# A change to a kernel

A Trainium2 kernel in Tile. Each change is traced through the code before it is run; then its result is given, and at the end why.

## The inputs

From the reference program:

~~~python
kernel_name = 'mk_decoder_preln_d1_seqx_r4_4b78f9'
~~~

The reference program's inputs, by name, type and shape:

~~~text
x: float32 [4, 512, 512]
ctx_1024: float32 [4, 512, 256]
L0_attn_w_qkv: float32 [1536, 512]
L0_attn_w_out: float32 [512, 512]
L0_attn_b_out: float32 [512]
L0_xattn_Wq: float32 [128, 256]
L0_xattn_bq: float32 [128]
L0_xattn_Wk: float32 [128, 256]
L0_xattn_bk: float32 [128]
L0_ffn_Wg: float32 [8, 512, 512]
L0_ffn_Wu: float32 [8, 512, 512]
L0_ffn_Wd: float32 [8, 512, 512]
L0_ffn_Ga: float32 [2, 512, 64]
L0_ffn_Gb: float32 [2, 64, 512]
L0_ffn_Ua: float32 [2, 512, 64]
L0_ffn_Ub: float32 [2, 64, 512]
L0_ffn_Da: float32 [2, 512, 64]
L0_ffn_Db: float32 [2, 64, 512]
L0_ffn_Wr: float32 [512, 8]
L0_ffn_temperature: float32 [1]
~~~

## The kernel

This version passes the check below. Parts that the changes do not touch are left out, as marked.

~~~python
import math
from contextlib import ExitStack
import concourse.bass as bass
import concourse.tile as tile
from concourse import mybir
from concourse.bass import ds, ts
from concourse.masks import make_identity
from concourse._compat import with_exitstack
F32 = mybir.dt.float32
F32R = mybir.dt.float32r
F16 = mybir.dt.float16
BF16 = mybir.dt.bfloat16
# ... lines 13 to 17 left out
PSUM = bass.MemoryType.PSUM
DRAM = bass.MemoryType.DRAM
XN_ACT = True
MAX_DEBT = 2000.0
LEAD = 14
X_FIRST = True
LOAD = 6
PITCH = (1900.0, 1900.0, 1900.0, 1700.0)
# ... lines 26 to 43 stand in the diff
FIRST = 3
SECOND = 2
JOBS = 1
VT = 2 * TILES
TABLE = {
    "upto": P,
    "upto_tile": P,
    "before_tile": P,
# ... lines 52 to 63 left out
def tile_decoder_layer(
    ctx: ExitStack,
# ... lines 66 to 75 left out
    Wg: bass.AP,
    Wu: bass.AP,
    Wd: bass.AP,
    GaT: bass.AP,
    Gb: bass.AP,
    UaT: bass.AP,
    Ub: bass.AP,
    DaT: bass.AP,
    Db: bass.AP,
# ... lines 85 to 88 left out
):
    nc = tc.nc
    B, S, D = x.shape
    C = ctxT.shape[1]
    E = Wg.shape[0]
    NL, R, _ = GaT.shape
    NT = S // P
    ND = D // P
    NC = C // P
    NB = S // P
    HD = 32
    H = D // HD
# ... lines 101 to 103 left out
    const = ctx.enter_context(tc.tile_pool(name="const", bufs=1))
    dram = ctx.enter_context(tc.tile_pool(name="dram", bufs=1, space=DRAM))
    xin = x.rearrange("b (i p) d -> b p i d", p=P)
    xout = out.rearrange("b (i p) d -> b p i d", p=P)
    rows_d = dram.tile([B * S, D + E], F32, name="rows_d")
    aT_d = [dram.tile([P, 2, NT, S], F32R, name=f"aT_d{b}") for b in range(B)]
    w_d = [dram.tile([P, 2, D], F32R, name=f"w_d{n}") for n in range(4 * ND)]
    def dma(dst, src):
# ... lines 112 to 118 stand in the diff
    def spend(moving):
        n = math.prod(moving.shape[1:])
        least = 25.0 if mybir.dt.size(moving.dtype) == 2 else 107.0
# ... lines 122 to 134 stand in the diff
            mh, ml = mov(c)
            matmul(pm, sh, mh, start=(c == chunks[0]), stop=False)
            matmul(pm, sh, ml, start=False, stop=False)
            matmul(pm, sl, mh, start=False, stop=(c == chunks[-1]))
            if c != chunks[-1]:
                yield MID
    def run(steps):
        for _ in steps:
            pass
# ... lines 144 to 149 left out
    before = const.tile([P, E, E], F32, name="before")
# ... lines 151 to 155 left out
    bo_sb = const.tile([P, D], F32, name="bo_sb")
    wr_raw = const.tile([P, ND, E], F32, name="wr_raw")
    itemp = const.tile([P, 1], F32, name="itemp")
    def constants():
        dma(bq_sb, bq)
        dma(bk_sb, bk)
        dma(bo_sb, b_out.to_broadcast([P, D]))
        dma(wr_raw, Wr.rearrange("(c p) e -> p c e", p=P))
        dma(itemp, temperature.to_broadcast([P, 1]))
        nc.vector.reciprocal(itemp, itemp)
    chosen = const.tile([P, E, B * NT], BF16, name="chosen")
# ... lines 167 to 169 left out
    tails = ctx.enter_context(ExitStack())
    xrp = tails.enter_context(tc.tile_pool(name="xrp", bufs=1, side="right"))
    half = tails.enter_context(tc.tile_pool(name="half", bufs=2, side="right"))
    tiles = tails.enter_context(tc.tile_pool(name="tiles", bufs=4, side="right"))
    wo = tails.enter_context(tc.tile_pool(name="wo", bufs=4, side="right"))
    work = tails.enter_context(tc.tile_pool(name="work", bufs=3, side="right"))
    stat = tails.enter_context(tc.tile_pool(name="stat", bufs=4, side="right"))
    rt = tails.enter_context(tc.tile_pool(name="rt", bufs=1, side="right"))
    ps_m = tails.enter_context(tc.tile_pool(name="ps_m", bufs=2, space=PSUM, side="right"))
    def pm_tile(name):
        return ps_m.tile([P, 512], F32, tag="pm", name=f"pm_{name}")
    def pair(name, pool):
        return tuple(pool.tile([P, 4, 512], F32R, tag="half", name=f"{name}_{w}") for w in "hl")
    def raw_tile(name):
        return work.tile([P, 512], F32, tag="raw", name=name)
    pm = pm_tile("warm")
    for _ in range(WARM):
        nc.tensor.matmul(pm, warm[:, 0:P], warm, start=True, stop=True)
    xr = {}
    def normed(rows, name):
# ... lines 190 to 192 left out
        st = new([6], "bn")
        mv = new([2], "mv")
        for k, (src, _) in enumerate(rows):
            nc.vector.bn_stats(st[:, k], src)
            nc.vector.bn_aggr(mv[:, k], st[:, k])
# ... lines 198 to 205 left out
        for k, (src, dst) in enumerate(rows):
            scale, bias = t[:, k : k + 1], nm[:, k : k + 1]
            if k % 4 < 2:
                nc.scalar.activation(dst, src, AF.Identity, bias=bias, scale=scale)
            else:
                nc.vector.tensor_scalar(dst, src, scale, bias, ALU.mult, ALU.add)
    def transposed(src, hi, lo, name, chunks=range(ND), psum=pm_tile):
        n = len(chunks)
        pt = psum(f"t{name}")[:, 0 : n * P].rearrange("p (c k) -> p c k", c=n)
        for k, c in enumerate(chunks):
            transpose(pt[:, k, :], src[:, ts(c, P)], ident)
        split_hi(hi, pt)
        split_lo(lo, pt, hi)
    def transposed_tile(src, name):
        t = tiles.tile([P, 2, ND, P], F32R, tag="tile", name=name)
        transposed(src, t[:, 0], t[:, 1], name)
        return t
    def idle(count):
        for _ in range(count):
            yield None
    def router(b, logits):
# ... lines 227 to 231 left out
        nc.vector.tensor_scalar(inh, logits, itemp, -80.0, ALU.mult, ALU.max)
# ... lines 233 to 239 left out
        nc.vector.tensor_scalar(dist, inh, GOLDEN_CENTER, None, ALU.subtract)
# ... lines 241 to 266 left out
        nc.vector.tensor_tensor(
            chosen[:, :, ds(b * NT, NT)],
# ... lines 269 to 284 left out
        dma(rows_d[ds(b * S, S), D : D + E].rearrange("(i p) e -> p i e", p=P), wz)
    current_tails = set()
    projected = set()
    def tail(b):
        shared = {"routed": 0}
        current_tails.update(range(NT))
        split = (range(ND),) if b < B - 1 else (range(ND - 1), range(ND - 1, ND))
        def load():
            shared["logits"] = rt.tile([P, NT, E], F32, tag="logits", name=f"logits_{b}")
            xr[b] = xrp.tile([P, NT, D], F32, tag="xr", name=f"xr{b}")
            tc.keep_in_program_order(dma(xr[b], xin[b]))
            for i in range(NT):
                nc.gpsimd.tensor_tensor(xr[b][:, i, :], xr[b][:, i, :], bo_sb, ALU.add)
            w = [wo.tile([P, 2, D], F32R, tag="wo", name=f"wo{c}_{b}") for c in range(ND)]
            for c in range(ND):
                dma(w[c], w_d[3 * ND + c])
            shared["w"] = w
            aT = pair(f"aTr_{b}", half)
            for k in range(2):
                dma(aT[k], aT_d[b][:, k])
            shared["aT"] = aT
            for i in range(NT):
                shared["o", i] = tiles.tile([P, 2, ND, P], F32R, tag="tile", name=f"oT_{b}_{i}")
        def turn(i, chunks):
            o, t = os_[b][:, i, :, :].rearrange("p h d -> p (h d)"), shared["o", i]
            hi, lo = (t[:, k, ds(chunks[0], len(chunks)), :] for k in range(2))
            transposed(o, hi, lo, f"o_{b}_{i}_{chunks[0]}", chunks)
# ... lines 312 to 316 left out
        def project(i, chunks):
            w, t = shared["w"], shared["o", i]
# ... lines 319 to 321 left out
        def most():
# ... lines 323 to 330 left out
            shared["most"] = True
        def begin():
# ... lines 333 to 335 left out
            for i in range(NT):
                turn(i, split[-1])
                shared[i] = True
                yield
        def chain(i):
            while i not in shared:
                yield clock[0] + 300.0
            aT = shared["aT"]
            row = xr[b][:, i, :]
            def norm(name):
                xn = raw_tile(f"xn{name}")
                normed([(row, xn)], name)
# ... lines 348 to 356 stand in the diff
            yield from pause(EVICTED)
            yield from product(
# ... lines 359 to 367 stand in the diff
                transpose(pt[:, ts(c, P)], xn[:, ts(c, P)], ident)
            xt = work.tile([P, D], F32, tag="xt", name=f"xtf_{b}_{i}", bufs=2)
            nc.scalar.copy(xt, pt)
            yield
            yield from pause(EVICTED)
            pm = pm_tile(f"lg_{b}_{i}")
            for c in range(ND):
                matmul(
                    pm[:, 0:E],
                    xt[:, ts(c, P)],
                    wr_raw[:, c, :],
                    start=(c == 0),
                    stop=(c == ND - 1),
                )
# ... lines 382 to 388 stand in the diff
        return rest if len(split) == 1 else (most(), rest)
    flat = out.rearrange("b s d -> (b s) d")
    ident_of = const.tile([P, E, FIRST + SECOND], I32, name="ident_of")
    held = const.tile([P, E], F32, name="held")
    def slot_tables(pool, name):
        whole = pool.tile([P, sum(TABLE.values())], F32, name=f"tables{name}")
        dma(whole, tables_in)
        tb, at = {}, 0
# ... lines 397 to 401 left out
        for n, k in enumerate(list(TABLE)[0:4]):
            tb[k] = counting[:, ts(n, P)]
        return tb
    class Slots:
        def __init__(self, pool, psum, tb, name):
            self.pool, self.psum, self.tb, self.name = pool, psum, tb, name
        def new(self, shape, dtype, tag, bufs=1):
            self.number = getattr(self, "number", 0) + 1
            return self.pool.tile(
                [P, *shape], dtype, tag=tag, name=f"{tag}{self.name}_{self.number}", bufs=bufs
            )
        def counts(self):
            new, tb = self.new, self.tb
            pm = self.psum(f"counts{self.name}")
            matmul(
                pm[:, 0:P],
                chosen.rearrange("p e a -> p (e a)"),
                tb["upto"],
                start=True,
                stop=True,
            )
            total = new([P], BF16, "total")
            nc.vector.tensor_copy(total, pm[:, P - 1 : P].to_broadcast([P, P]))
            local = new([P], F32, "local")
            nc.scalar.copy(local, pm[:, 0:P])
            yield
            yield from pause(EVICTED)
            pm = self.psum(f"bases{self.name}")
            matmul(pm[:, 0:P], total, tb["upto_tile"], start=True, stop=True)
            matmul(
                pm[:, P : P + 1], tb["before_tile"], total[:, 0:1], start=True, stop=True
            )
            matmul(pm[:, P + 1 : P + 2], tb["same"], total[:, 0:1], start=True, stop=True)
            ends = self.ends = new([E, VT + 1], F32, "ends")
            nc.gpsimd.memset(ends[:, :, 0:1], -1.0)
            first, others = ends[:, :, 1 : TILES + 1], ends[:, :, TILES + 1 : VT + 1]
            nc.vector.tensor_copy(first, pm[:, 0:P].rearrange("p (e a) -> p e a", e=E))
            base = new([2], F32, "base")
            nc.scalar.copy(base, pm[:, P : P + 2])
            nc.vector.tensor_tensor(
                others, tb["end"].rearrange("p (e a) -> p e a", e=E), first, ALU.subtract
            )
            nc.vector.tensor_tensor(
                others,
                others,
                ends[:, :, TILES : TILES + 1].to_broadcast([P, E, TILES]),
                ALU.add,
            )
            self.count = ends[:, :, TILES]
            upto = [new([P], F32, f"upto{w}") for w in range(2)]
            nc.vector.tensor_scalar(upto[0], local, base[:, 0:1], None, ALU.add)
            nc.vector.scalar_tensor_tensor(
                upto[1], tb["number"], base[:, 1:2], upto[0], ALU.add, ALU.subtract
            )
            self.upto = upto
            yield
        def part(self, k0, n, first=None):
            new = self.new
            slot = self.slot = new([n, E], F32, "slot")
            col = self.tb["slot"][:, ds(k0, n)].unsqueeze(2).to_broadcast([P, n, E])
            if first is None:
# ... lines 463 to 475 left out
            for w in range(2):
                at = w * TILES
                nc.vector.tensor_tensor(
# ... lines 479 to 481 left out
                    ALU.subtract,
# ... lines 483 to 485 left out
            for k in range(n):
                pm = self.psum(f"hot{self.name}_{k0}_{k}").bitcast(F32R)
                for w in range(2):
                    transpose(
                        pm[:, ts(w, P)], hot[:, k, w].rearrange("p e a -> p (e a)"), identr
                    )
                t = new([2 * P], F32R, "hotT", bufs=n)
                nc.scalar.copy(t, pm[:, 0 : 2 * P].bitcast(F32))
                self.hots.append(t)
# ... lines 495 to 497 left out
            second = new([n, E], F32, "second")
            nc.vector.tensor_scalar(
                second, tile_of, float(TILES), -float(TILES * P), ALU.is_ge, ALU.mult
            )
            nc.vector.scalar_tensor_tensor(
                tile_of, tile_of, float(P), second, ALU.mult, ALU.add
            )
        def experts(self, e, at):
            new, slot = self.new, self.slot
            n = len(self.hots)
            own = [new([2, P], F32R, f"own{w}", bufs=2) for w in range(2)]
            for w in range(2):
                nc.vector.tensor_tensor(
                    own[w],
                    self.upto[w].unsqueeze(1).to_broadcast([P, 2, P]),
                    self.tb["expert"][:, ds(e, 2)].unsqueeze(2).to_broadcast([P, 2, P]),
                    ALU.mult,
                )
            yield from pause(EVICTED)
            before = new([n, 2], F32, "before", bufs=2)
            for k in range(0, n, 2):
                m = min(2, n - k)
                pm = self.psum(f"upto{self.name}_{e}_{at}_{k}")
                pm = pm.rearrange("p (k e t) -> p k e t", k=2, e=2)
                for q in range(m):
                    for w in range(2):
                        matmul(
                            pm[:, q].rearrange("p e t -> p (e t)"),
                            self.hots[k + q][:, ts(w, P)],
                            own[w].rearrange("p e t -> p (e t)"),
                            start=(w == 0),
                            stop=(w == 1),
                        )
                le = new([2, 2, P], BF16, "le", bufs=2)
                nc.vector.tensor_tensor(
                    le[:, 0:m],
                    pm[:, 0:m],
                    slot[:, ds(k, m), ds(e, 2)].unsqueeze(3).to_broadcast([P, m, 2, P]),
                    ALU.is_le,
                )
                nc.vector.tensor_reduce(before[:, ds(k, m), :], le[:, 0:m], AX.X, ALU.add)
                yield
            nc.vector.tensor_tensor(before, before, self.tile_of[:, :, ds(e, 2)], ALU.add)
            nc.vector.tensor_copy(
                ident_of[:, ds(e, 2), ds(at, n)], before.rearrange("p k e -> p e k")
            )
    def first_lists(pool):
        s = Slots(pool, pm_tile, slot_tables(pool, "1"), "1")
        yield from s.counts()
        yield from s.part(0, FIRST)
        nc.vector.tensor_scalar(held, s.count, float(FIRST * P), None, ALU.min)
        for e in range(0, E, 2):
            yield from s.experts(e, 0)
    order = ORDER
    pools, taken, mids = {}, {}, {}
    merged = [dram.tile([NL * D, D], F32, name=f"merged{k}") for k in range(3)]
    parts = (range(FIRST), range(FIRST, FIRST + SECOND))
    def turned_tile(name):
        return ps_x.tile([P, 512], F32, tag="pt", name=name)
    def gather(idx, name, pool, rows=B * S):
        g = pool.tile([P, D + E], F32R, tag="g", name=f"g{name}", bufs=GATHERS)
# ... lines 559 to 562 left out
            bass.IndirectOffsetOnAxis(ap=idx.bitcast(U32), axis=0),
        )
        return g
    def scatter(idx, y):
        nc.gpsimd.indirect_dma_start(
            flat[:, :],
            bass.IndirectOffsetOnAxis(ap=idx.bitcast(U32), axis=0),
            y[:, :],
# ... lines 571 to 616 stand in the diff
    def rows_in(e, h):
        n = len(parts[h])
        xt = [
            pools[h].tile([P, ND, n * P], F32R, tag=f"xt{w}", name=f"xt{w}_{e}_{h}", bufs=1)
            for w in "hl"
        ]
        scales = []
        for i, k in enumerate(parts[h]):
            g = gather(ident_of[:, e, k : k + 1], f"_{e}_{k}", pools[h], (B - 1 + h) * S)
            pt = turned_tile(f"xt_{e}_{k}")
            for c in range(ND):
                transpose(pt.bitcast(F32R)[:, ts(c, P)], g[:, ts(c, P)], identr)
            pt3 = pt.rearrange("p (c k) -> p c k", c=ND)
            hi, lo = (t[:, :, ts(i, P)] for t in xt)
            split_hi(hi, pt3)
            split_lo(lo, pt3, hi)
            wcol = pools[0].tile([P, 1], F32, tag="wcol", name=f"wcol_{e}_{k}", bufs=12)
            nc.gpsimd.tensor_copy(wcol, g.bitcast(F32)[:, D + e : D + e + 1])
            scales.append(wcol)
            yield
        taken[e, h] = xt, scales
    def up(e, h, w):
        n = len(parts[h]) * P
        xt = taken[e, h][0]
        mid = mids[e, h] = []
        for f in range(ND):
            pg = ps_g.tile([P, S], F32, tag="pg", name=f"pg_{e}_{h}_{f}")[:, 0:n]
            pu = ps_g.tile([P, S], F32, tag="pu", name=f"pu_{e}_{h}_{f}")[:, 0:n]
            for k, p in ((0, pg), (1, pu)):
                hi, lo = w[k, f]
                yield from mm3(
                    p,
                    lambda c: (hi[:, c, :], lo[:, c, :]),
                    lambda c: (xt[0][:, c, :], xt[1][:, c, :]),
                    range(ND),
                )
                yield
            sg = pools[0].tile([P, n], F32, tag="sg", name=f"sg_{e}_{h}_{f}", bufs=3)
            nc.scalar.activation(sg, pg, AF.Silu)
            nc.vector.tensor_tensor(sg, sg, pu, ALU.mult)
            hi, lo = (
                pools[h].tile([P, n], F32R, tag="mid", name=f"mid{w_}_{e}_{h}_{f}", bufs=2 * ND)
                for w_ in "hl"
            )
            split_hi(hi, sg)
            split_lo(lo, sg, hi)
            mid.append((hi, lo))
    def down(e, h, w):
        mid, scales = mids[e, h], taken[e, h][1]
        for i, k in enumerate(parts[h]):
            po = ps_o.tile([P, D], F32, tag="po", name=f"pd_{e}_{k}")
            run(mm3(
                po,
                lambda f: (mid[f][0][:, ts(i, P)], mid[f][1][:, ts(i, P)]),
                lambda f: w[2, f],
                range(ND),
            ))
            y = pools[1].tile([P, D], F32, tag="y", name=f"y_{e}_{k}", bufs=4)
            nc.scalar.activation(y, po, AF.Copy, scale=scales[i])
            scatter(ident_of[:, e, k : k + 1], y)
    class Jobs:
        def __init__(self, pool, lists):
            new = lambda shape, name, dtype=F32: pool.tile([P, *shape], dtype, name=f"jobs_{name}")
            self.lists = lists
            more = new([E], "more")
            nc.vector.tensor_tensor(more, lists.count, held, ALU.subtract)
# ... lines 683 to 687 left out
            nc.vector.tensor_scalar(more, more, -float(SECOND), 0.0, ALU.add, ALU.max)
# ... lines 689 to 699 left out
            nc.vector.scalar_tensor_tensor(
                self.base, behind, -float(P), held, ALU.mult, ALU.add
            )
            self.tokens = []
            for w in range(2):
                t = new([P], f"tokens{w}", F32R)
                nc.vector.tensor_copy(t, lists.upto[w])
                self.tokens.append(t)
        def plan(self, number, small, psum):
            lists, tb = self.lists, self.lists.tb
            names = iter(range(1000))
            def new(shape, dtype=F32):
                n = next(names)
                return small.tile([P, *shape], dtype, tag=f"job{n}", name=f"job{n}_{len(made)}")
            made.append(None)
# ... lines 715 to 761 left out
            second = new([1])
# ... lines 763 to 775 left out
            nc.vector.tensor_scalar(row_f, tb["slot"][:, 0:ND], e, None, ALU.add)
# ... lines 777 to 790 left out
        def load(self, ks, pool):
            row = self.state[2]
            for k in ks:
                w = (Wg, Wu, Wd)[k]
                raw = pool.tile([P, ND, D], F32, tag="wraw", name=f"job_w{k}_{len(made)}")
# ... lines 796 to 809 left out
        def work(self):
            new, psum, row, g, scale, idx = self.state
# ... lines 812 to 833 left out
    fill = []
    ready = {}
    current = []
    def step():
# ... lines 838 to 841 left out
        while k < len(fill):
# ... lines 843 to 845 left out
            got = next(fill[k], fill)
# ... lines 847 to 856 left out
    def steps_while(condition):
        while condition():
            if not step():
                clock[0] += 100.0
    os_ = {}
    done = set()
    last_tail = []
    with ExitStack() as s1:
        att = s1.enter_context(tc.tile_pool(name="att", bufs=1))
        aw = s1.enter_context(tc.tile_pool(name="aw", bufs=2))
        ast = s1.enter_context(tc.tile_pool(name="ast", bufs=3))
# ... lines 868 to 871 left out
        ps_t = s1.enter_context(tc.tile_pool(name="ps_t", bufs=2, space=PSUM))
# ... lines 873 to 890 left out
        def weight(b, n, tag="w"):
# ... lines 892 to 895 left out
            hi, lo = w[:, 0, :], w[:, 1, :]
            if n < 2 * ND:
                g, k = n // 2, n % 2
                if n in (2, 3):
                    raw = tiles.tile([P, D], F32, tag="tile", name=f"wraw{n}")
                else:
                    raw = raw_tile(f"wraw{n}")
                src = w_qkvT[:, ds(k * D + g * P, P)].rearrange("(c p) f -> p c f", p=P)
# ... lines 904 to 909 left out
            elif n < 3 * ND:
                raw = raw_tile(f"wraw{n}")
# ... lines 912 to 914 left out
            else:
                c = n - 3 * ND
                raw = raw_tile(f"wraw{n}")
# ... lines 918 to 931 left out
            sums = ps_t.tile([P, S], F32, tag="st", name="scales")
# ... lines 933 to 965 left out
            row = ps_t.tile([P, S], F32, tag="st", name="scale_row")
# ... lines 967 to 971 left out
            return ps_t.tile([P, S], F32, tag="st", name=f"st_{name}")
        def input_norm(b):
            hl = xTa[b] = pair(f"xTa_{b}", xap)
            step = NT if b == 0 else 2
            for i0 in range(0, NT, step):
                turn = range(i0, i0 + step)
                if b == 0:
                    x0 = half.tile([P, NT, D], F32, tag="half", name="x0")
                    raws = {i: x0[:, i, :] for i in turn}
                else:
                    raws = {
                        i: xap.tile([P, D], F32, tag="xa", name=f"x_{b}_{i}", bufs=2) for i in turn
                    }
                for i in turn:
                    got = dma(raws[i], xin[b, :, i, :])
# ... lines 987 to 990 left out
                for i in turn:
                    transposed(
# ... lines 993 to 996 left out
                        psum=st_tile if b == 0 and i < 2 else pm_tile,
# ... lines 998 to 1002 left out
        def project_qk(b, g):
# ... lines 1004 to 1008 left out
            for k in range(2):
# ... lines 1010 to 1015 left out
                if b == 0 and g == 0:
                    dst = (qst, kst)[k][0]
# ... lines 1018 to 1039 left out
        def project_v(b):
            vm[b] = []
            w = [weight(b, 2 * ND + c) for c in range(ND)]
            for i in range(NB):
# ... lines 1044 to 1047 left out
                yield from mm3(
                    pm,
                    lambda c: (xTa[b][0][:, c, ts(i, P)], xTa[b][1][:, c, ts(i, P)]),
# ... lines 1051 to 1054 left out
                nc.scalar.copy(v[:, :, 0:HD], v3)
                nc.vector.tensor_tensor(v[:, :, HD + 1 : VW], v3, v[:, :, 0:HD], ALU.subtract)
                yield
            vm[b].append(None)
        exs = {}
        def score_units(n):
            q_, k_ = qst[n % RING], kst[n % RING]
            nm = ast.tile([P, NT, 2, NB], F32, tag="nm", name=f"nm_{n}")
            for h in range(2):
                for i in range(NT):
                    sp = ps_s.tile([P, S], F32, tag="s", name=f"s_{n}_{h}_{i}")
                    matmul(
                        sp,
                        q_[0 : 3 * HD, h, ts(i, P)],
# ... lines 1069 to 1079 left out
                    if h == 1 and i == NT - 1:
                        mx = maxes[n % 2]
                        nc.vector.tensor_copy(mx[:, :, :, 0:NB], nm)
                        nc.vector.tensor_tensor(
# ... lines 1084 to 1086 left out
                            ALU.subtract,
                        )
                        low = ast.tile([P, NT, 2], F32, tag="low", name=f"low_{n}")
                        nc.vector.tensor_reduce(low, nm, AX.X, ALU.min)
                        ex = ast.tile([P, NT, 2, NB], F32, tag="ex", name=f"ex_{n}")
                        nc.vector.tensor_tensor(
                            ex, low.unsqueeze(3).to_broadcast([P, NT, 2, NB]), nm, ALU.subtract
# ... lines 1094 to 1098 left out
            if n == 0:
                pt = ps_t.tile([P, S], F32, tag="st", name="mx_0").bitcast(F32R)
            else:
                pt = pm_tile(f"mx_{n}").bitcast(F32R)
            for i in range(NT):
                transpose(
                    pt[0 : 2 * HD, ts(i, P)], mx[:, i, :, :].rearrange("p h r -> p (h r)"), identr
                )
            for h in range(2):
                nc.scalar.copy(
                    q_[3 * HD : 3 * HD + 2 * NB, h, :], pt[ds(h * HD, 2 * NB), :].bitcast(F32)
                )
        def all_scores():
            late = None
            for n in range(len(pairs)):
                units = score_units(n)
                for u in range(UNITS):
                    next(units)
                    if late is not None and next(late, late) is late:
                        late = None
                    yield
                if n == 0:
                    run(units)
                else:
                    late = units
            run(late)
        def value_units():
            pend = []
            avs = {}
            def values(n, h, j, ph, pl, ow, bw):
# ... lines 1129 to 1136 left out
                for i in range(NT):
                    o = av[:, i, j % 2, :]
                    matmul(o, ph[:, ts(i, P)], v[:, 0 : HD + 1], start=True, stop=False)
                    matmul(
                        o[:, 0:HD], ph[:, ts(i, P)], v[:, HD + 1 : VW], start=False, stop=False
                    )
                    matmul(o, pl[:, ts(i, P)], v[:, 0 : HD + 1], start=False, stop=True)
                if j % 2 == 0:
                    return
                js = ds(j - 1, 2)
                w = bw[:, :, h, js]
                nc.vector.tensor_tensor(w, exs[n][:, :, h, js], av[:, :, :, HD], ALU.mult)
                nc.vector.tensor_tensor(
                    ow[:, :, js, :],
                    av[:, :, :, 0:HD],
                    w.unsqueeze(3).to_broadcast([P, NT, 2, HD]),
# ... lines 1153 to 1162 stand in the diff
                        done.add(q)
                    if h == 1:
                        rl = ast.tile([P, NT, 2], F32, tag="rl", name=f"rl_{n}")
                        nc.vector.tensor_reduce(rl, bw, AX.X, ALU.add)
                        nc.vector.reciprocal(rl, rl)
                        og = os_[b][:, :, ds(2 * q, 2), :]
                        nc.gpsimd.tensor_tensor(
                            og, og, rl.unsqueeze(3).to_broadcast([P, NT, 2, HD]), ALU.mult
                        )
            for n, (b, q) in enumerate(pairs):
# ... lines 1173 to 1176 left out
                for h in range(2):
                    ow = aw.tile([P, NT, NB, HD], F32, tag="ow", name=f"ow_{n}_{h}")
                    for j in range(NB):
                        if len(pend) > LAG:
                            values(*pend.pop(0))
                        st = ps_t.tile([P, S], F32, tag="st", name=f"st_{n}_{h}_{j}")
                        matmul(
                            st,
                            k_[0 : 3 * HD + 2 * NB, h, ts(j, P)],
                            q_[0 : 3 * HD + 2 * NB, h, :],
# ... lines 1187 to 1198 stand in the diff
                values(*pend.pop(0))
        wx = att.tile([P, 2, 2, NC, P], F32R, tag="wx", name="wx")
        def cross_projections():
            for k, src in enumerate((WqT, WkT)):
                raw = raw_tile(f"wx{k}_raw")[:, 0 : NC * P].rearrange("p (c d) -> p c d", c=NC)
                dma(raw, src.rearrange("(c p) d -> p c d", p=P))
                split_hi(wx[:, k, 0], raw)
                split_lo(wx[:, k, 1], raw, wx[:, k, 0])
        def cross_weights(b):
            def hl_tile(name):
                return tiles.tile([P, 2, S], F32R, tag="tile", name=f"{name}_{b}")
            cT = [hl_tile(f"cT{c}") for c in range(NC)]
            for c in range(NC):
                raw = raw_tile(f"cr_{b}_{c}")
                dma(raw, ctxT[b, ts(c, P), :])
                split_hi(cT[c][:, 0, :], raw)
                split_lo(cT[c][:, 1, :], raw, cT[c][:, 0, :])
            yield from pause(EVICTED)
            qk = [hl_tile("qx"), hl_tile("kx")]
            for k, bias in enumerate((bq_sb, bk_sb)):
# ... lines 1219 to 1227 left out
                split_hi(qk[k][:, 0, :], full)
                split_lo(qk[k][:, 1, :], full, qk[k][:, 0, :])
# ... lines 1230 to 1233 left out
            def turn(i):
                transposed(
                    ps[i], aT[0][:, :, ts(i, P)], aT[1][:, :, ts(i, P)], f"x_{b}_{i}"
                )
            for i in range(NT):
                pm = pm_tile(f"xs_{b}_{i}")
                yield from mm3(
                    pm,
                    lambda c: (qk[0][:, 0, ts(i, P)], qk[0][:, 1, ts(i, P)]),
# ... lines 1243 to 1252 left out
                ps.append(p)
# ... lines 1254 to 1259 left out
            for w in range(2):
                dma(aT_d[b][:, w], aT[w])
# ... lines 1262 to 1268 left out
        run(input_norm(0))
        run(project_qk(0, 0))
# ... lines 1271 to 1273 left out
        def score(upto):
            nonlocal scored
            while scored < upto:
                next(scores, None)
                scored += 1
        score(UNITS + 1)
        run(project_v(0))
        crossed = set()
        def cross_stream(batches):
            for b in batches:
                while current_tails:
                    yield clock[0] + 300.0
                yield from cross_weights(b)
                crossed.add(b)
        def last():
            while current_tails or B - 1 not in crossed:
                yield clock[0] + 300.0
            most, rest = tail(B - 1)
            last_tail.extend(rest)
            yield from first_lists(lists)
            while len(done) < SPLIT_AFTER:
                yield clock[0] + 300.0
# ... lines 1296 to 1304 left out
        with ExitStack():
            stacked = 2
            values = value_units()
            due = clock[0]
            for u in range(len(pairs) * UNITS):
                b = u // (H * NB)
                if u % (H * NB) == 0:
                    if b == 0:
                        fill.extend((rest(), cross_stream(CROSS[0])))
                    if b + 1 < B:
                        steps_while(lambda: len(vm.get(b, ())) <= NB)
                        fill.append(project(b + 1))
                if b > 0 and u % (H * NB) == LAG + 1:
                    steps_while(lambda: b - 1 not in crossed)
                    fill[0:0] = tail(b - 1)
                    fill.append(cross_stream(CROSS[b]))
                    if b == B - 1:
                        steps_while(lambda: len(vm.get(b, ())) <= NB)
                        proj.close()
                        lists = s1.enter_context(tc.tile_pool(name="lists", bufs=1))
                        fill.append(last())
                while stacked < len(pairs) and UNITS * stacked <= u + LEAD + LOAD:
                    m = pairs[stacked]
                    if (m[0], m[1] // 2, 1) not in scr:
                        if UNITS * stacked > u + UNITS + 3:
                            break
                        steps_while(lambda: (m[0], m[1] // 2, 1) not in scr)
                    stack(stacked)
                    stacked += 1
                if u % (H * NB) == 0:
                    steps_while(lambda: len(vm.get(b, ())) <= NB)
                due = max(due + PITCH[b], clock[0] - MAX_DEBT)
                next(values)
# ... lines 1338 to 1343 left out
                while clock[0] < due and step():
                    pass
                clock[0] = max(clock[0], due - PITCH[b] + LEAST_PITCH)
            run(scores)
            run(values)
            steps_while(lambda: fill)
    sl = ctx.enter_context(ExitStack())
    slp = sl.enter_context(tc.tile_pool(name="slp", bufs=1))
    s3 = ctx.enter_context(ExitStack())
    wraw = s3.enter_context(tc.tile_pool(name="wraw", bufs=2))
    wsp = s3.enter_context(tc.tile_pool(name="wsp", bufs=WSP))
    pools[0] = s3.enter_context(tc.tile_pool(name="ffn0", bufs=1))
    ps_g = s3.enter_context(tc.tile_pool(name="ps_g", bufs=2, space=PSUM))
    ps_x = s3.enter_context(tc.tile_pool(name="ps_x", bufs=2, space=PSUM))
# ... lines 1358 to 1389 stand in the diff
            jobs.plan(number, pools["low"], turned_tile)
        if n == LOAD_AT:
            jobs.load((0, 1), pools["job"])
        if n == WORK_AT:
            jobs.load((2,), wraw)
# ... lines 1395 to 1406 stand in the diff
    count = nc.values_load(jobs.count[0:1, :], min_val=0, max_val=E * TILES)
    with tc.If(count > JOBS):
        with ExitStack() as s4:
            jp = s4.enter_context(tc.tile_pool(name="jobs", bufs=2))
            ps_j = s4.enter_context(tc.tile_pool(name="ps_j", bufs=4, space=PSUM))
            nc.vector.memset(number, float(JOBS))
            with tc.For_i(JOBS, count, 1):
                jobs.plan(
                    number, jp, lambda name: ps_j.tile([P, 512], F32, tag="job", name=name)
# ... lines 1416 to 1419 left out
_OUTS = [((4, 512, 512), "float32")]
# ... lines 1421 to 1423 left out
    same = e[:, None] == e[None, :]
# ... lines 1425 to 1436 left out
def kernel(**inputs):
# ... lines 1438 to 1446 left out
    laid_out = {
# ... lines 1448 to 1456 left out
        "Wg": plain("L0_ffn_Wg"),
        "Wu": plain("L0_ffn_Wu"),
        "Wd": plain("L0_ffn_Wd"),
        "GaT": turned("L0_ffn_Ga"),
        "Gb": plain("L0_ffn_Gb"),
        "UaT": turned("L0_ffn_Ua"),
        "Ub": plain("L0_ffn_Ub"),
        "DaT": turned("L0_ffn_Da"),
        "Db": plain("L0_ffn_Db"),
# ... lines 1466 to 1471 left out
    for name, value in laid_out.items():
        a = _np.ascontiguousarray(value)
        arrays[f"in_{name}_dram"] = a
        args.append(
            nc.dram_tensor(
                f"in_{name}_dram", a.shape, _mybir.dt.from_np(a.dtype), kind="ExternalInput"
            ).ap()
        )
    for i, (shape, dtype) in enumerate(_OUTS):
        dt = _mybir.dt.from_np(_np.dtype(dtype))
        args.append(nc.dram_tensor(f"out_{i}_dram", shape, dt, kind="ExternalOutput").ap())
# ... lines 1483 to 1485 left out
    got = tuple(r.results[0][f"out_{i}_dram"] for i in range(len(_OUTS)))
    return got[0]
~~~

## The check

Each version is built for the chip and then run in the instruction-level simulator with its race detector on. The run must end, and the outputs must be finite and agree with the reference within bounds. A version can fail by a data race, a semaphore race, a deadlock, NaN or inf, wrong values, a read of memory that it has not written, or a refusal by the build. The simulator fills memory that was never written with NaN and refuses most reads of bytes that still belong to an earlier tile. Tile gives a tile its slot at its first write; tiles of one tag take their slots in the order in which the code first writes them, while other ready work may be reordered; a deadlock over slots is found when the kernel is built.

## Change 1, to the kernel above

~~~diff
--- before.py
+++ after.py
@@ -26,18 +26,26 @@
 LEAST_PITCH = 1300.0
 NORMED = 6000.0
 EVICTED = 1500.0
-LAG = 3
+LAG = 4
 VM_BUFS = 8
 MID = "mid"
 WSP = 24
+MERGE = 2
+PIN_W = True
+PIN_U = True
+LATE = 26
+LATE2 = 32
+LATE_PL = (3,)
+PBUFS = 5
+P32BUFS = 3
 WARM = 32
 SPLIT_AFTER = 6
 CROSS = ((0,), (1,), (2,), (3,))
-ORDER = [2, 3, 4, 0, 1, 5, 6, 7]
-PAIRS_AT = {0: 4, 2: 0, 4: 6}
-PLAN_AT = 3
+ORDER = [2, 3, 4, 5, 6, 7, 0, 1]
+PAIRS_AT = {1: 4, 4: 6, 7: 0}
+PLAN_AT = 4
 LOAD_AT = 8
-WORK_AT = 12
+WORK_AT = 11
 GATHERS = 3
 P = 128
 TILES = 16
@@ -112,7 +120,7 @@
         dst, src = (t.bitcast(F32) if t.dtype == F32R else t for t in (dst, src))
         return nc.sync.dma_start(dst, src)
     def split_hi(dst, src):
-        nc.scalar.copy(dst, src)
+        return nc.scalar.copy(dst, src)
     def split_lo(dst, src, hi):
         nc.vector.tensor_tensor(dst, src, hi.bitcast(F32), ALU.subtract)
     clock = [0.0]
@@ -122,13 +130,19 @@
         passes = 2 if moving.dtype == F32 else 1
         clock[0] += passes * max(least, n / 2.4)
     def matmul(pm, stationary, moving, start, stop):
-        nc.tensor.matmul(pm, stationary, moving, start=start, stop=stop)
+        got = nc.tensor.matmul(pm, stationary, moving, start=start, stop=stop)
+        if pin:
+            tc.keep_in_program_order(got)
+            pin.clear()
         spend(moving)
     def transpose(pt, src, unit):
         nc.tensor.transpose(pt, src, unit)
         clock[0] += 54.0 * (1 if src.dtype == F32R else 2)
+    waits = [True]
+    pin = []
     def pause(ns):
-        yield clock[0] + ns
+        if waits[0]:
+            yield clock[0] + ns
     def mm3(pm, stat, mov, chunks):
         for c in chunks:
             sh, sl = stat(c)
@@ -348,9 +362,12 @@
                 return xn
             yield from pause(EVICTED)
             yield from project(i, split[-1])
+            projected.add(i)
+            if not waits[0]:
+                yield
             xn = norm(f"x_{b}_{i}")
-            projected.add(i)
-            yield
+            if waits[0]:
+                yield
             yield from pause(NORMED)
             t = transposed_tile(xn, f"x_{b}_{i}")
             yield
@@ -359,9 +376,12 @@
                 i, t, lambda c: (aT[0][:, c, :], aT[1][:, c, :]), range(ND), f"px_{b}_{i}"
             )
             dma(xout[b, :, i, :], row)
+            if not waits[0]:
+                yield
             xn = norm(f"f_{b}_{i}")
             dma(rows_d[ds((b * NT + i) * P, P), 0:D], xn)
-            yield
+            if waits[0]:
+                yield
             yield from pause(NORMED)
             pt = pm_tile(f"tf_{b}_{i}")
             for c in range(ND):
@@ -382,7 +402,8 @@
             nc.scalar.copy(shared["logits"][:, i, :], pm[:, 0:E])
             shared["routed"] += 1
             if shared["routed"] == NT:
-                router(b, shared["logits"])
+                with tc.high_priority() if b == B - 1 else ExitStack():
+                    router(b, shared["logits"])
             current_tails.discard(i)
             yield
         rest = [begin()] + [chain(i) for i in range(NT)]
@@ -571,46 +592,48 @@
             None,
             compute_op=ALU.add,
         )
-    def raw_weights(e, pool, low_pool, psum):
+    def merge(e, k):
+        raw = pools["job"].tile([P, ND, D], F32, tag="wraw", name=f"mraw{e}_{k}")
+        dma(raw, (Wg, Wu, Wd)[k][e].rearrange("(c p) f -> p c f", p=P))
+        a, bb = ((GaT, Gb), (UaT, Ub), (DaT, Db))[k]
+        def low(tag, dtype):
+            return pools["low"].tile([P, 2, D], dtype, tag=tag, name=f"{tag}{e}_{k}", bufs=1)
+        both = low("lraw", F32)
+        for n in range(2):
+            dma(both[ds(n * R, R), 0, :], a[e])
+            dma(both[ds(n * R, R), 1, :], bb[e])
+        hi, lo = low("lhi", F32R), low("llo", F32R)
+        split_hi(hi, both)
+        split_lo(lo, both, hi)
+        st = pools["low"].tile([P, D], F32R, tag="lst", name=f"lst{e}_{k}", bufs=1)
+        nc.vector.tensor_copy(st[0:R, :], hi[0:R, 0, :].bitcast(F32))
+        nc.vector.tensor_copy(st[R:P, :], lo[R:P, 0, :].bitcast(F32))
+        yield
+        for c in range(ND):
+            pl = ps_o.tile([P, D], F32, tag="po", name=f"lr_{e}_{k}_{c}")
+            matmul(pl, st[:, ts(c, P)], hi[:, 1, :], start=True, stop=False)
+            matmul(pl, hi[0:R, 0, ts(c, P)], lo[0:R, 1, :], start=False, stop=True)
+            nc.vector.tensor_tensor(raw[:, c, :], raw[:, c, :], pl, ALU.add)
+        dma(merged[k][ds(e * D, D), :].rearrange("(c p) f -> p c f", p=P), raw)
+    def load_expert(e, visit=""):
+        pieces = {}
         raws = []
-        for k, w in enumerate((Wg, Wu, Wd)):
-            raw = pool.tile([P, ND, D], F32, tag="wraw", name=f"wraw{e}_{k}")
-            dma(raw, w[e].rearrange("(c p) f -> p c f", p=P))
-            if e < NL:
-                a, bb = ((GaT, Gb), (UaT, Ub), (DaT, Db))[k]
-                low = lambda t, dt: low_pool.tile([P, 2, D], dt, tag=t, name=f"{t}{e}_{k}", bufs=1)
-                both = low("lraw", F32)
-                for n in range(2):
-                    dma(both[ds(n * R, R), 0, :], a[e])
-                    dma(both[ds(n * R, R), 1, :], bb[e])
-                hi, lo = low("lhi", F32R), low("llo", F32R)
-                split_hi(hi, both)
-                split_lo(lo, both, hi)
-                st = low_pool.tile([P, D], F32R, tag="lst", name=f"lst{e}_{k}", bufs=1)
-                nc.vector.tensor_copy(st[0:R, :], hi[0:R, 0, :].bitcast(F32))
-                nc.vector.tensor_copy(st[R:P, :], lo[R:P, 0, :].bitcast(F32))
-                for c in range(ND):
-                    pl = psum(f"lr_{e}_{k}_{c}")
-                    matmul(pl, st[:, ts(c, P)], hi[:, 1, :], start=True, stop=False)
-                    matmul(
-                        pl, hi[0:R, 0, ts(c, P)], lo[0:R, 1, :], start=False, stop=True
-                    )
-                    nc.vector.tensor_tensor(raw[:, c, :], raw[:, c, :], pl, ALU.add)
-                dma(merged[k][ds(e * D, D), :].rearrange("(c p) f -> p c f", p=P), raw)
+        for k, all_ in enumerate(merged if e < NL else (Wg, Wu, Wd)):
+            src = all_[ds(e * D, D), :] if e < NL else all_[e]
+            raw = wraw.tile([P, ND, D], F32, tag="wraw", name=f"wraw{e}{visit}_{k}")
+            dma(raw, src.rearrange("(c p) f -> p c f", p=P))
             raws.append(raw)
-        return raws
-    def load_expert(e):
-        pieces = {}
-        raws = raw_weights(e, wraw, pools.get("low"), turned_tile)
         for k, f in [(k, f) for f in range(ND) for k in range(2)] + [(2, f) for f in range(ND)]:
-            hi = wsp.tile([P, D], F32R, tag="w", name=f"wh{e}_{k}_{f}")
-            lo = wsp.tile([P, D], F32R, tag="w", name=f"wl{e}_{k}_{f}")
+            hi = wsp.tile([P, D], F32R, tag="w", name=f"wh{e}{visit}_{k}_{f}")
+            lo = wsp.tile([P, D], F32R, tag="w", name=f"wl{e}{visit}_{k}_{f}")
             if k < 2:
                 src = raws[k][:, :, ts(f, P)]
                 hi3, lo3 = (t.rearrange("p (c f) -> p c f", c=ND) for t in (hi, lo))
             else:
                 src, hi3, lo3 = raws[k][:, f, :], hi, lo
-            split_hi(hi3, src)
+            got = split_hi(hi3, src)
+            if PIN_W and e == order[1] and (k, f) == (0, 0):
+                tc.keep_in_program_order(got)
             split_lo(lo3, src, hi3)
             pieces[k, f] = (hi3, lo3)
         return pieces
@@ -1153,10 +1176,11 @@
                     ALU.mult,
                 )
                 if j == NB - 1:
-                    nc.gpsimd.tensor_tensor(
+                    eng = nc.vector if n >= LATE else nc.gpsimd
+                    eng.tensor_tensor(
                         ow[:, :, 0:2, :], ow[:, :, 0:2, :], ow[:, :, 2:4, :], ALU.add
                     )
-                    nc.gpsimd.tensor_tensor(
+                    eng.tensor_tensor(
                         os_[b][:, :, head, :], ow[:, :, 0, :], ow[:, :, 1, :], ALU.add
                     )
                     if h == 1 and b == B - 1:
@@ -1187,12 +1211,13 @@
                             start=True,
                             stop=True,
                         )
-                        p32 = aw.tile([P, S], F32, tag="p32", name=f"p32_{n}_{h}_{j}", bufs=3)
+                        p32 = aw.tile([P, S], F32, tag="p32", name=f"p32_{n}_{h}_{j}", bufs=P32BUFS)
                         nc.scalar.activation(p32, st, AF.Exp, scale=SCALE)
-                        ph = aw.tile([P, S], F16, tag="ph", name=f"ph_{n}_{h}_{j}", bufs=4)
+                        ph = aw.tile([P, S], F16, tag="ph", name=f"ph_{n}_{h}_{j}", bufs=PBUFS)
                         nc.scalar.activation(ph, st, AF.Exp, scale=SCALE)
-                        pl = aw.tile([P, S], F16, tag="pl", name=f"pl_{n}_{h}_{j}", bufs=4)
-                        nc.gpsimd.tensor_tensor(pl, p32, ph, ALU.subtract)
+                        pl = aw.tile([P, S], F16, tag="pl", name=f"pl_{n}_{h}_{j}", bufs=PBUFS)
+                        eng = nc.vector if n >= LATE2 and j in LATE_PL else nc.gpsimd
+                        eng.tensor_tensor(pl, p32, ph, ALU.subtract)
                         pend.append((n, h, j, ph, pl, ow, bw))
                         yield
             while pend:
@@ -1358,32 +1383,44 @@
     w = {order[0]: load_expert(order[0])}
     second = Slots(slp, turned_tile, slot_tables(slp, "2"), "2")
     def early():
-        while len(projected) < NT:
-            yield clock[0] + 300.0
         yield from rows_in(order[0], 0)
         yield from pause(NORMED)
         yield from up(order[0], 0, w[order[0]])
-    projected.clear()
-    with ExitStack():
-        fill.extend(last_tail)
-        fill.append(early())
-        steps_while(lambda: fill)
+    waits[0] = False
+    run(last_tail.pop(0))
+    def stage(stream):
+        while True:
+            got = next(stream, stream)
+            if got is not MID:
+                return got is not stream
+    for i in (*range(NT), *range(NT), *range(NT), *(0, 1, 0, 2, 1, 3, 2, 3)):
+        stage(last_tail[i])
+    for t in last_tail:
+        run(t)
+    run(early())
+    waits[0] = True
     tails.close()
     s2 = ctx.enter_context(ExitStack())
     pools[1] = s2.enter_context(tc.tile_pool(name="ffn1", bufs=1, side="right"))
     pools["job"] = s2.enter_context(tc.tile_pool(name="job", bufs=2, side="right"))
     pools["low"] = s2.enter_context(tc.tile_pool(name="low", bufs=1, side="right"))
     ps_o = s2.enter_context(tc.tile_pool(name="ps_o", bufs=2, space=PSUM, side="right"))
-    run(second.counts())
-    run(second.part(0, SECOND, held))
-    run(second.experts(order[0], FIRST))
     number = slp.tile([P, 1], F32, name="number")
     assert JOBS == 1
-    units = [(e, h) for e in order for h in range(2)]
+    units = [(order[0], 0)] + [(e, h) for e in order[1:] for h in range(2)] + [(order[0], 1)]
+    w[order[1]] = load_expert(order[1])
     run(rows_in(*units[1]))
-    for n, (e, h) in enumerate(units):
-        if n > 0:
-            run(up(e, h, w[e]))
+    if PIN_U:
+        pin.append(True)
+    for n in range(1, len(units)):
+        e, h = units[n]
+        run(up(e, h, w[e]))
+        if n == 1:
+            down(*units[0], w[order[0]])
+            with tc.high_priority():
+                run(second.counts())
+                run(second.part(0, SECOND, held))
+                run(second.experts(order[0], FIRST))
         if n == PLAN_AT:
             jobs = Jobs(slp, second)
             nc.gpsimd.memset(number, 0.0)
@@ -1395,12 +1432,18 @@
             jobs.work()
         if n in PAIRS_AT:
             run(second.experts(PAIRS_AT[n], FIRST))
-        if 0 < n and n + 1 < len(units):
+        if n + 1 < len(units):
             run(rows_in(*units[n + 1]))
-        if n > 0:
+        if n > 1:
             down(*units[n - 1], w[units[n - 1][0]])
-        if h == 0 and n + 2 < len(units):
-            w[units[n + 2][0]] = load_expert(units[n + 2][0])
+        if MERGE <= n <= MERGE + NL * 3:
+            if n > MERGE:
+                run(merging)
+            if n < MERGE + NL * 3:
+                merging = merge((n - MERGE) // 3, (n - MERGE) % 3)
+                next(merging)
+        if n + 2 < len(units) and units[n + 2][0] != units[n + 1][0]:
+            w[units[n + 2][0]] = load_expert(units[n + 2][0], "" if n + 3 < len(units) else "again")
     down(*units[-1], w[units[-1][0]])
     s2.close()
     s3.close()
~~~

### Trace

1. The diff in order.
 - Constants: `LAG` 3→4, new `ORDER`, `PAIRS_AT`, `PLAN_AT`, `WORK_AT`, merge and pin constants.
 - `split_hi` returns its instruction. `matmul` pins one instruction. `pause` can be silent.
 - `chain`: yields moved. `router` of the last batch gets high priority.
 - `raw_weights` splits into `merge` (job tag `wraw`, low tags, PSUM tag `po`, DRAM `merged`) and a `load_expert` that reads `merged` for e < NL.
 - Value units: two adds move to VectorE for n >= 26. `ph` and `pl` go from 4 to 5 buffers.
 - Driver: last tail staged by hand, `early()` run at once, `units` reordered with (2,1) last, expert 2 loaded twice, second lists built at n == 1.

2. `LAG`. `if len(pend) > LAG: values(*pend.pop(0))`. At relative unit 5 `pend` holds units 0..4, so unit 0 is popped before unit 5 writes `ph`. Four older pairs plus the new one are live, which equals `PBUFS` = 5. The last unit of batch b-1 is popped at relative unit 4. `tail(b - 1)` is inserted at `LAG + 1` = 5, so its reads of `os_[b-1]` follow the writes in program order. This closes.

3. Space. `ph` and `pl` are F16 [P, 512], 1 KiB each, so growth is 2 KiB per partition. The attention pools' total cannot be formed, because several allocations are left out. `P32BUFS` is still 3.

4. VectorE adds. `pairs` has 4·8 = 32 entries, n = 0..31. `LATE` = 26 moves the adds on `ow` and `os_`, SBUF tiles that a GpSimd operand already required; all start at partition 0, so no two-quadrant pair arises. `LATE2` = 32 is never met.

5. Last tail. Does hand staging exhaust tag `tile` (4 buffers)? `run(last_tail.pop(0))` runs `begin`, which fills the four `shared["o", i]`. Round one projects each i, the last reads of those four. Round two writes `x_b_i`, each taking a freed slot. Round three runs the products. The series 0,1,0,2,1,3,2,3 then has at most two `xt` tiles open, against `bufs=2`. Any extra yield in the omitted part of `project` only shifts stages, and `run(t)` finishes the rest. The fourth finished chain calls `router`. `MID` is skipped by `stage`. No wait loop can spin: `most` belongs to the earlier fill, as far as printed lines show; lines 1296 to 1304 are left out.

6. Units by hand: 0 (2,0), 1 (3,0), 2 (3,1), 3 (4,0), 4 (4,1), 5 (5,0), 6 (5,1), 7 (6,0), 8 (6,1), 9 (7,0), 10 (7,1), 11 (0,0), 12 (0,1), 13 (1,0), 14 (1,1), 15 (2,1). Loads: n=1 expert 4, n=3 expert 5, n=5 expert 6, n=7 expert 7, n=9 expert 0, n=11 expert 1, n=13 expert 2 "again". Expert 3 is loaded before the loop. Every `w[e]` exists before its `up`.

7. Lists. `ident_of` columns 3..4: experts 2,3 at n=1, before `rows_in(3,1)` at the end of n=1. Experts 4,5 at n=1, needed at n=3. Experts 6,7 at n=4, needed at n=7. Experts 0,1 at n=7, needed at n=11. `rows_in(2,1)` at n=14 reads the n=1 result. `Jobs` at n=4 follows `counts`. All writes come first.

8. Merges. `both` holds two blocks of R over P partitions, so R = 64. The two groups GaT[e] for e < NL suggest NL small, and experts 0 and 1 fit the old order. With NL = 2, merges start at n=2..7 as (0,0),(0,1),(0,2),(1,0),(1,1),(1,2), and finish at n=3..8. `load_expert(0)` reads at n=9, `load_expert(1)` at n=11. `jobs.load((0, 1), …)` at n=8 can need `merged[0]` and `merged[1]`, whose last part (1,1) finished at n=7. `load((2,))` at n=11 follows `merged[2]`'s n=8 write. `merged` are DRAM tiles, so Tile orders write against read.

9. Job tag `wraw`, two slots. At n=8 the raw of merge (1,2) is held and `jobs.load` writes two more tiles before `run(merging)`. The second waits for that merge's store. The store needs the low tiles, two `po` banks and PE work, none of which needs the job tile. The loader's omitted lines could contain a blocking form, but nothing printed does. Low tags have one buffer and each merge finishes before the next starts.

10. Is there a slot cycle on `mid`? (2,0) and (3,0) both use `pools[0]`, with `bufs=2 * ND` = 8. `up(2,0)` fills all 8. `up(3,0)` needs 8 more, while `down(*units[0], …)` comes later in program order. The writes to `mid` wait for `down(2,0)`. That needs old mids, expert 2's `w[2, f]`, `po` (first used here), `y` and `ident_of`, and nothing from `up(3,0)`. Meanwhile `up(3,0)` may proceed until f=3: `sg` has 3 buffers, so f=3's SiLU parks. Its `pg` takes the bank freed by f=1's SiLU. Parked ScalarE work does not hold the scheduler, since other ready work may be reordered; `down(2,0)` is ready and is scheduled, and its release frees the mids. This closes without a cycle.

11. Same shape at the end: (1,1) then (2,1), both `pools[1]`. `down(1,1)` depends on nothing of `up(2,1)`. Same closure.

12. Tag `w`, 24 slots, 24 tiles per expert. Expert 3's first 16 tiles take slots freed by `up(2,0)`. Its last 8 need `down(2,0)`, while `up(3,0)` uses only the first 16. "Again" likewise: 16 slots freed by `up(1,1)` at n=14, 8 by `down(1,1)` at n=15. No cycle.

13. Pins. The pinned `split_hi` of expert 3 needs `wh2_0_0` released by `up(2,0)`, earlier in program. If the pin held back every engine, `raw3_2`'s load stands before it and needs a slot that later splits release: a cycle. `keep_in_program_order` is not printed; within one engine's queue no ScalarE instruction before the pinned `split_hi` depends on it or on a later one. The pinned matmul in `up(3,0)` needs only earlier `rows_in`, early splits and a `pg` slot freed by `up(2,0)`. No failure is shown.

14. High priority at n=1. `counts` uses `turned_tile` slots behind `rows_in(3,0)`'s three `pt` tiles. Those copy into `xt`, one buffer, freed by `up(2,0)`. Tag order holds and no cycle forms. PSUM banks: `pg` 2, `pu` 2, `pt` 2, `po` 2 = 8, as before. The PSUM page of the Trainium skill gives 8 banks per partition.

15. Values. The (2,0) scatter now comes at n=1, after every `dma(xout…)` in program order, and scatters add into `flat` under tracked order. The second load of expert 2 yields the same bytes from `Wg[2]`. `wcol` has 12 buffers; at most about 8 are live. The merge arithmetic is unchanged.

16. Weighing. No certain fault was found. The riskiest new access is `mid` for (3,0), written before `down(2,0)`; it closes because `down(2,0)` reads nothing produced after it. Residual risks are pin semantics (D) and 2 KiB of space (H). The forecast is a pass.

Verdict before the run: it passes the check (chance of passing: 77 in 100).

### Result

The version passed the check.

## Why change 1 passed

A near version deadlocked:

~~~text
DeadlockException: Deadlock detected!
Tile xtf_3_2_11220 (needed by I-11221, InstTensorCopy from kernel.py::383) is waiting for a slot of tag 'xt' of pool 'work' (bufs=2); all of that tag's slots are held by xtf_3_0_11170, xtf_3_1_11195.
Tile pm_lg_3_0_11247 (needed by I-11248, InstMatmult from kernel.py::130) is waiting for a slot of tag 'pm' of pool 'ps_m' (bufs=2); all of that tag's slots are held by pm_tf_3_2_11215, pm_tf_3_3_11240.
Tile wraw4_1_11895 (needed by I-11896, InstDMACopy from kernel.py::118) is waiting for a slot of tag 'wraw' of pool 'wraw' (bufs=2); all of that tag's slots are held by wraw3_2_11515, wraw4_0_11893.
[cut]
~~~

From that version to this one (the hunks that bear on the fault; 9 others are left out):

~~~diff
--- before.py
+++ after.py
@@ -1386,6 +1394,8 @@
             if got is not MID:
                 return got is not stream
-    while last_tail:
-        last_tail[:] = [t for t in last_tail if stage(t)]
+    for i in (*range(NT), *range(NT), *range(NT), *(0, 1, 0, 2, 1, 3, 2, 3)):
+        stage(last_tail[i])
+    for t in last_tail:
+        run(t)
     run(early())
     waits[0] = True
~~~

The easiest place to break is the last batch's tail, now staged by hand with `waits[0] = False`. A chain takes a `pm` slot for its `pt`, copies it to `xt` (`bufs=2`), yields, then needs another `pm` slot for `lg` before its `xt` is released.

The near version ran `last_tail[:] = [t for t in last_tail if stage(t)]`, so all four chains reached `xt` before any `lg`. The message shows the cycle. `xtf_3_2` waits for `xtf_3_0` or `xtf_3_1`. `pm_lg_3_0`, whose matmuls would release `xtf_3_0`, waits for `pm`, held by `pm_tf_3_2` and `pm_tf_3_3`. Those two are released only by copies into `xt`.

The passing version keeps three full rounds, then uses `(0, 1, 0, 2, 1, 3, 2, 3)`: tf0, tf1, lg0, tf2, lg1, tf3, lg2, lg3. Chain 2's `xt` comes after chain 0's `lg`, chain 3's after chain 1's, so two slots of each tag suffice.

The rule comes from the check and the message: tiles of one tag get slots in the order of first writes. The `wraw4_1` line is likely backlog behind that cycle; the message is cut. The near version failed at build, so nothing of it reached a chip.

The trace in hindsight. The forecast was right. Step 5 decided it: the series has "at most two `xt` tiles open". It left out tag `pm`, the other half of the cycle, and step 16 ranked `mid` riskiest instead.

Step 5 is false in "`begin`, which fills the four `shared["o", i]`": its printed loop turns only `split[-1]`, one chunk of four. It is also wrong that an extra yield in `project` "only shifts stages": with one more stage per chain, the fixed series would run tf0, tf1, tf2 and tf3 before any lg, which is the near version's cycle.

The unit list, loads, list columns, merge trips with NL = 2, 24 `w` tiles, 8 `mid` tiles and 8 PSUM banks recount correctly.

The pass settles the doubts of step 3 on space and step 13 on the pins for the build. Steps 3, 5, 8, 9 and 13 rested partly on left-out lines or a guess (NL, `project`, the job loader, pin semantics).

To carry over. When generators that share small tags are interleaved by hand, write out the first writes per tag and check that no stage holding one tag's last slots waits for another tag whose release comes later in that order and itself needs those slots. Check the pair of tags together (here `xt` and `pm`), not each alone.
